# A change to a kernel

A Trainium2 kernel in raw Bass. Each change is traced through the code before it is run; then its result is given, and at the end why.

## The inputs

The reference program's inputs, by name, type and shape:

~~~text
L0_attn_x: float32 [4, 1024, 128]
L0_attn_W1: float32 [128, 256]
L0_attn_b1: float32 [256]
L0_attn_W2: float32 [128, 256]
L0_attn_b2: float32 [256]
L0_attn_conv_w: float32 [256, 4]
L0_attn_conv_b: float32 [256]
L0_attn_A_log: float32 [256, 16]
L0_attn_x_proj_w: float32 [256, 96]
L0_attn_dt_proj_w: float32 [64, 256]
L0_attn_dt_proj_b: float32 [256]
L0_attn_D_skip: float32 [256]
L0_attn_Wo: float32 [256, 128]
L0_attn_bo: float32 [128]
L0_ffn_router_w: float32 [8, 128]
L0_ffn_gate_w: float32 [8, 352, 128]
L0_ffn_up_w: float32 [8, 352, 128]
L0_ffn_down_w: float32 [8, 128, 352]
L0_c: float32 [4, 128]
L0_wmod: float32 [128, 768]
~~~

## The kernel

This version passes the check below. Parts that the changes do not touch are left out, as marked.

~~~python
from contextlib import ExitStack
import concourse.bass as bass
from concourse import mybir
fp32 = mybir.dt.float32
fp32r = mybir.dt.float32r
int32 = mybir.dt.int32
ALU = mybir.AluOpType
ACT = mybir.ActivationFunctionType
AX = mybir.AxisListType
ds = bass.ds
P = 128
BATCH, SEQ, HID = 4, 1024, 128
MLP, NSTATE, DTRANK, CONVK = 256, 16, 64, 4
EXPERTS, INTER, TOPK = 8, 352, 2
NTOK = BATCH * SEQ
HALVES = MLP // P
BANK = 512
CH = SEQ // P
SEG = SEQ // BANK
LN_EPS = 1e-5
PROJ = DTRANK + 2 * NSTATE
GAPS = 2 * NSTATE
RING, DA_SLOTS, C_SLOTS = 4, 4, 2
INNER = [(c * P, min(P, INTER - c * P)) for c in range(-(-INTER // P))]
NIN = len(INNER)
XS_SLOTS = 4
# ... lines 27 to 32 stand in the diff
        eng.wait_ge(signal, count)
def value(eng, count):
    return count if isinstance(count, int) else eng.snap(eng.to_reg(count))
def adaln_kernel(nc, xT_d, w1_d, w2_d, wo_d, xproj_d, dtw_d, alog_d, conv_d, cols_d, bo_d, router_d,
                 gate_d, up_d, down_d, cT_d, wmod_d, outT_d, xs_d, ys_d):
    ctx = ExitStack()
    with ctx:
        def sb(name, shape, dt=fp32):
            return ctx.enter_context(nc.sbuf_tensor(name, shape, dt))
# ... lines 42 to 51 left out
        wo = sb("wo", [P, HALVES, HID])
# ... lines 53 to 67 left out
        before = sb("before", [P, EXPERTS, EXPERTS])
        tile_i = sb("tile_i", [P, ROW_TILES], int32)
        tile_f = sb("tile_f", [P, ROW_TILES])
        rowbase = sb("rowbase", [P, 1])
        xcsq = sb("xcsq", [P, 2, SEQ])
        xc, sq = xcsq[:, 0, :], xcsq[:, 1, :]
        hT = sb("hT", [P, SEQ])
        h2r = sb("h2r", [P, CH, HID])
# ... lines 76 to 85 stand in the diff
        dA = sb("dA", [P, DA_SLOTS, SEQ])
        ring = sb("ring", [P, RING, HALVES, SEQ])
        small = sb("small", [P, 6, CH])
        RW = CH * EXPERTS
        prob = sb("prob", [P, RW])
        stat = sb("stat", [P, 2, CH])
        ahead = sb("ahead", [P, RW * EXPERTS])
        ties = sb("ties", [P, RW * EXPERTS])
        rank = sb("rank", [P, RW])
        chosen = sb("chosen", [P, TOPK, RW])
        both = sb("both", [P, RW])
# ... lines 97 to 106 left out
        pos = sb("pos", [P, TOPK * CH], int32)
        pos_all = sb("pos_all", [P, BATCH, TOPK * CH], int32)
        pos_g = sb("pos_g", [P, TOPK * CH], int32)
        wsel = sb("wsel", [P, BATCH, TOPK * CH])
        past = sb("past", [P, ROW_TILES * EXPERTS])
        expert_f = sb("expert_f", [P, ROW_TILES])
        expert = sb("expert", [P, TILES], int32)
        ubv = ubm[:, :].rearrange("p (a s) -> p a s", a=HALVES)
        ub, ubpad = ubv[:, :, P - CONVK + 1:], ubv[:, :, P - CONVK + 1:P]
        yg = z
        o_sb = sq
        v_sb = z
        e_sb = ubm[:, 0:HALVES * SEQ].rearrange("p (a s) -> p a s", a=HALVES)
# ... lines 120 to 140 stand in the diff
            return psum[:, i * BANK:(i + n) * BANK]
        PY = bank(0, 4)
# ... lines 143 to 153 stand in the diff
        read = {n: sem(f"{n}_read") for n in PIECES}
        READS = {"xproj": 3, "prefix": 2}
        loaded = {n: sem(f"load_{n}") for n in ("c", "attn", "gateup", "down")}
        loaded_x = [sem(f"loaded_x{b}") for b in range(BATCH)]
# ... lines 158 to 160 left out
        sq_ready = [sem(f"sq{k}_ready") for k in range(2)]
# ... lines 162 to 166 left out
        pad_clear, conv_step = ([sem(f"{n}{a}") for a in range(HALVES)] for n in ("pad_clear", "conv_step"))
# ... lines 168 to 171 left out
        b_filled, dbu_ready, c_filled, c_copied, da_ready, scanned, prod_ready, summed = (
            sem(n) for n in ("b_filled", "dbu_ready", "c_filled", "c_copied", "da_ready", "scanned", "prod_ready",
                             "summed"))
        y_out, x1_ready = sem("y_out"), sem("x1_ready")
        route, prob_exp, chosen_ready, pos_ready, table_written, table_cleared, rowstep, wsum, wsel_ready, place, table = (
            sem(n) for n in ("route", "prob_exp", "chosen_ready", "pos_ready", "table_written", "table_cleared", "rowstep",
                             "wsum", "wsel_ready", "place", "table"))
        xs_loaded = [sem(f"xs_loaded{k}") for k in range(XS_SLOTS)]
        xt_filled, xt_read, g_filled, u_filled, tanh_ready, sg_ready, inner_ready, it_filled, it_read, o_filled, o_read = (
            sem(n) for n in ("xt_filled", "xt_read", "g_filled", "u_filled", "tanh_ready", "sg_ready", "inner_ready",
                             "it_filled", "it_read", "o_filled", "o_read"))
        ys_stored = [sem(f"ys_stored{k}") for k in range(XS_SLOTS)]
        pos_back, gathered, mixed, mt_filled, mt_read, stored = (
            sem(n) for n in ("pos_back", "gathered", "mixed", "mt_filled", "mt_read", "stored"))
# ... lines 186 to 189 left out
        def writes(b):
            return 16 * b * TOPK * CH
        def scattered_before(eng, b):
            if isinstance(b, int):
                wait(eng, table_written, writes(b))
            else:
                eng.wait_ge(prod_ready, (b + 1) * NSTATE + 1)
        def each_gap(b, work):
            for gap in range(GAPS):
                work(gap, b)
        def rows(first, inside, last, eng):
            first(0)
# ... lines 202 to 212 stand in the diff
                    for k in range(XS_SLOTS):
                        tile(i * XS_SLOTS + k, k, i)
                combine(b)
                at = until
            if at < rounds - 1:
                with eng.Fori(at, rounds - 1) as i:
                    for k in range(XS_SLOTS):
                        tile(i * XS_SLOTS + k, k, i)
            for k in range(XS_SLOTS + 3):
                tile((rounds - 1) * XS_SLOTS + k, k, rounds - 1)
            combine(BATCH - 1)
        @block.sync
        def _(sp):
            sp.dma_start(cT[:, :], cT_d).then_inc(loaded["c"], 16)
            sp.dma_start(wmod, wmod_d.rearrange("h (k m) -> h k m", k=6)).then_inc(loaded["c"], 16)
            sp.dma_start(bo[:, :], bo_d).then_inc(loaded["c"], 16)
            sp.dma_start(xT[:, 0:SEQ], xT_d[:, 0:SEQ]).then_inc(loaded_x[0], 16)
            sp.dma_start(w1[:, :], w1_d).then_inc(loaded["attn"], 16)
            sp.dma_start(w2[:, :], w2_d).then_inc(loaded["attn"], 16)
            sp.dma_start(wo[:, :, :], wo_d.rearrange("(a p) m -> p a m", p=P)).then_inc(loaded["attn"], 16)
            sp.dma_start(xproj[:, :, :], xproj_d.rearrange("(a p) m -> p a m", p=P)).then_inc(loaded["attn"], 16)
            sp.dma_start(dtw[:, :], dtw_d).then_inc(loaded["attn"], 16)
            sp.dma_start(A[:, :, :], alog_d.rearrange("(a p) m -> p a m", p=P)).then_inc(loaded["attn"], 16)
            sp.dma_start(conv[:, :, :], conv_d.rearrange("(a p) m -> p a m", p=P)).then_inc(loaded["attn"], 16)
            sp.dma_start(cols[:, :, :], cols_d.rearrange("p (k a) -> p k a", k=5)).then_inc(loaded["attn"], 16)
            sp.dma_start(router[:, :], router_d).then_inc(loaded["attn"], 16)
            for b in range(1, BATCH):
# ... lines 240 to 273 stand in the diff
            for k in range(XS_SLOTS):
                sp.wait_ge(ys_stored[k], 16 * (TILES // XS_SLOTS))
        @block.gpsimd
        def _(pool):
# ... lines 278 to 282 left out
            nc.gpsimd.iota(tile_i[:, :], pattern=[[1, ROW_TILES]], base=0, channel_multiplier=0).then_inc(setup, 1)
# ... lines 284 to 288 left out
            nc.gpsimd.affine_select(out=before[:, :, :], in_=before[:, :, :], compare_op=ALU.is_gt, fill=0.0, base=0,
                                    pattern=[[1, EXPERTS], [-1, EXPERTS]], channel_multiplier=0).then_inc(setup, 1)
            def tail(gap, b):
                if gap == 23:
                    row = value(pool, b + 1)
                    pool.wait_ge(table_cleared, 16 * BATCH)
                    pool.wait_ge(pos_ready, row)
                    pool.wait_ge(read["rows"], row)
                if 23 <= gap < 23 + CH:
# ... lines 298 to 304 stand in the diff
            def scan(b, tail_b):
                for n in range(NSTATE):
                    step = b * NSTATE + n
                    pool.wait_ge(scanned, (step + 1) * HALVES)
                    pool.wait_ge(c_copied, (step + 1) * SEG)
                    nc.gpsimd.tensor_tensor(ring[:, n % RING], ring[:, n % RING],
                                            Csb[:, n % C_SLOTS, :].unsqueeze(1).to_broadcast([P, HALVES, SEQ]),
                                            ALU.mult).then_inc(prod_ready, 1)
# ... lines 313 to 317 left out
            for b in range(BATCH):
                pool.wait_ge(table_written, writes(BATCH))
                for k in range(XS_SLOTS):
                    pool.wait_ge(ys_stored[k], 16 * (ROW_TILES // XS_SLOTS) * (b + 1))
                pool.wait_ge(pos_back, b + 1)
# ... lines 323 to 327 left out
        def _(pe):
            def product(out, lhsT, rhs, start=True, stop=True):
                return nc.tensor.matmul(out, lhsT, rhs, start=start, stop=stop)
            def turn(out, block_in, start=True):
                return nc.tensor.matmul(out, block_in, ident[0:block_in.shape[0], 0:block_in.shape[0]],
                                        is_transpose=True, start=start, stop=True, skip_group_check=True)
# ... lines 334 to 339 left out
            def mean(b, k):
                def work():
                    for g in range(SEG):
                        last = product(PF[:, g * BANK:(g + 1) * BANK], mean_w[:, :], xT[:, ds(b * SEQ + g * BANK, BANK)])
                    return last
                fill(f"mean{k}", b, work)
            def var(b, k):
                pe.wait_ge(sq_ready[k], b + 1)
                def work():
                    for c in range(CH):
                        last = product(PF[:, c:c + 1], sq[:, c * P:(c + 1) * P], mean_w[:, 0:1])
                    return last
                fill(f"var{k}", b, work)
            def rstd(b, k):
                pe.wait_ge(rstd_ready[k], b + 1)
                def work():
                    for c in range(CH):
                        last = turn(PF[:, c * P:(c + 1) * P], small[:, 5, c:c + 1].to_broadcast([P, P]))
                    return last
                fill(f"rstd{k}", b, work)
            def from_h(name, b, w, a):
                def work():
                    for g in range(SEG):
                        last = product(PF[:, g * BANK:(g + 1) * BANK], w[:, a * P:(a + 1) * P],
                                       hT[:, g * BANK:(g + 1) * BANK])
# ... lines 365 to 371 stand in the diff
                        for row in range(BATCH):
                            pe.wait_ge(loaded_x[row], 16)
                    mean(b, 0)
# ... lines 375 to 384 left out
                if gap == 19:
                    pe.wait_ge(u_ready, b + 1)
                    def work():
                        for g in range(SEG):
                            for a in range(HALVES):
                                last = product(PF[0:PROJ, g * BANK:(g + 1) * BANK], xproj[:, a, :],
# ... lines 391 to 393 left out
                if gap in (21, 23):
                    a = gap // 2 - 10
                    def work():
                        for g in range(SEG):
                            last = product(PF[:, g * BANK:(g + 1) * BANK], dtw[:, a * P:(a + 1) * P],
                                           xdt[:, g * BANK:(g + 1) * BANK])
# ... lines 400 to 407 stand in the diff
                            last = turn(PF[:, c * P:(c + 1) * P], ysb[:, c, a * P:(a + 1) * P])
                        return last
                    fill(f"yT{a}", b, work)
                if gap == 9:
                    pe.wait_ge(read["yT1"], b + 1)
                    def work():
                        for g in range(SEG):
                            for a in range(HALVES):
                                last = product(PF[:, g * BANK:(g + 1) * BANK], wo[:, a, :],
                                               yg[:, a, g * BANK:(g + 1) * BANK], a == 0, a == HALVES - 1)
                        return last
                    fill("wo", b, work)
                if gap == 11:
                    pe.wait_ge(x1_ready, b + 1)
                    mean(b, 1)
                if gap == 13:
                    var(b, 1)
                if gap == 15:
                    rstd(b, 1)
                if gap == 17:
                    pe.wait_ge(h_ready[1], b + 1)
                    def work():
                        for c in range(CH):
                            last = product(PF[:, c * EXPERTS:(c + 1) * EXPERTS], hT[:, c * P:(c + 1) * P], router[:, :])
                        return last
                    fill("logit", b, work)
                if gap == 18:
                    def work():
                        for c in range(CH):
                            last = turn(PF[:, c * P:(c + 1) * P], hT[:, c * P:(c + 1) * P])
                        return last
                    fill("rows", b, work)
                if gap == 22:
                    pe.wait_ge(chosen_ready, b + 1)
                    def work():
                        product(PF[:, 0:RW], below[:, :], both[:, :])
                        return product(PF[:, BANK:BANK + RW], ones[:, :], both[:, :])
                    fill("prefix", b, work)
            def add_state(b, n):
                pe.wait_ge(prod_ready, b * NSTATE + n + 1)
                for c in range(CH):
                    for a in range(HALVES):
                        last = turn(PYc[:, c, a * P:(a + 1) * P], ring[:, n % RING, a, c * P:(c + 1) * P], start=False)
# ... lines 451 to 492 left out
            for k in range(6):
                last = product(PBC[0][:, k * BATCH:(k + 1) * BATCH], wmod[:, k, :], siluc[:, :])
            last.then_inc(mod_filled, 1)
# ... lines 496 to 498 left out
            each_gap(0, front)
            fill_b(0, 0)
            rows(lambda b: scan(b, None, b + 1), lambda b: scan(b, b - 1, b + 1), lambda b: scan(b, b - 1, None), pe)
# ... lines 502 to 518 stand in the diff
                for c, (i0, w) in enumerate(INNER):
                    last = turn(PI[0:w, c * P:(c + 1) * P], inner[:, par % 2, i0:i0 + w])
                last.then_inc(it_filled, 1)
            def down(k, par):
                e = pe.value_load(expert[0:1, ds(k, 1)], min_val=0, max_val=EXPERTS - 1)
# ... lines 524 to 533 stand in the diff
                    for c in range(CH // SEG):
                        last = turn(PM[:, c * P:(c + 1) * P], mix[:, g * (CH // SEG) + c, :])
                    last.then_inc(mt_filled, 1)
            def tile(k, par, rnd):
                static = isinstance(k, int)
                if not static or k + 1 < TILES:
                    slot = (par + 1) % XS_SLOTS
# ... lines 541 to 547 stand in the diff
                    gate_up(k, par)
# ... lines 549 to 556 stand in the diff
                act.wait_ge(read[f"mean{k}"], b + 1)
                nc.scalar.activation(sq, xc, ACT.Square).then_inc(sq_ready[k], 1)
            def rsqrt_seed(b, k):
                act.wait_ge(read[f"var{k}"], b + 1)
# ... lines 561 to 563 left out
            def modulate(b, k):
                count = value(act, b + 1)
                act.wait_ge(mod_step, MOD_STEPS)
                act.wait_ge(read[f"rstd{k}"], count)
                nc.scalar.activation(hT[:, :], xc, ACT.Identity, scale=mod[:, 3 * k + 1, ds(b, 1)],
                                     bias=mod[:, 3 * k, ds(b, 1)]).then_inc(h_ready[k], 1)
            def front(gap, b):
                par = b % 2
# ... lines 572 to 582 left out
                if gap in (13, 15):
                    a = gap // 2 - 6
                    count = value(act, b + 1)
# ... lines 586 to 612 left out
            def tail(gap, b):
                if gap == 3:
                    act.wait_ge(summed, NSTATE * (b + 1))
                    nc.scalar.copy(ysb[:, :, :].rearrange("p c m -> p (c m)"), PY).then_inc(y_out, 1)
                if gap == 9:
                    count = value(act, b + 1)
                    act.wait_ge(mod_step, MOD_STEPS)
                    act.wait_ge(filled["wo"], count)
                    nc.scalar.activation(o_sb, PF, ACT.Identity, scale=gahalf[:, ds(b, 1)], bias=gabo[:, ds(b, 1)]
                                         ).then_inc(read["wo"], 1)
                if gap == 12:
                    square(b, 1)
                if gap == 14:
                    rsqrt_seed(b, 1)
                if gap == 16:
                    modulate(b, 1)
                if gap == 18:
                    act.wait_ge(route, b * 12 + 2)
                    nc.scalar.activation(prob[:, :], prob[:, :], ACT.Exp).then_inc(prob_exp, 1)
                if gap == 19:
                    act.wait_ge(filled["rows"], b + 1)
                    act.wait_ge(table_cleared, 16 * BATCH)
                    scattered_before(act, b)
                    nc.scalar.copy(h2r[:, :, :].rearrange("p c h -> p (c h)"), PF).then_inc(read["rows"], 1)
# ... lines 637 to 652 left out
            def scan(b, tail_b, front_b):
                for n in range(NSTATE):
                    step = b * NSTATE + n
                    wait(act, prod_ready, step - C_SLOTS + 1)
# ... lines 657 to 666 left out
            nc.scalar.activation(siluc[:, :], cT[:, :], ACT.Silu).then_inc(siluc_ready, 1)
            act.wait_ge(loaded["attn"], 16 * ATTN_LOADS)
            nc.scalar.activation(A[:, :, :], A[:, :, :], ACT.Exp).then_inc(a_exp, 1)
            act.wait_ge(mod_step, MOD_STEPS)
# ... lines 671 to 677 stand in the diff
                    act.wait_ge(g_filled, k + 1)
                    wait(act, sg_ready, k - 1)
                    nc.scalar.activation(th[:, par % 2, :], PG(par)[:, 0:INTER], ACT.Tanh, scale=0.5
                                         ).then_inc(tanh_ready, 1)
                if not static or 0 <= k - 1 < TILES:
                    act.wait_ge(it_filled, k)
                    wait(act, o_filled, k - 2)
                    nc.scalar.copy(innerT[:, (par - 1) % 2, :], PI[:, 0:NIN * P]).then_inc(it_read, 1)
# ... lines 686 to 692 stand in the diff
        def _(dve):
            V = nc.vector
            def center(b, k):
                dve.wait_ge(filled[f"mean{k}"], b + 1)
                V.tensor_tensor(xc, xT[:, ds(b * SEQ, SEQ)], PF, ALU.subtract).then_inc(read[f"mean{k}"], 1)
            def variance(b, k):
                dve.wait_ge(filled[f"var{k}"], b + 1)
                V.tensor_scalar(small[:, 0, :], PF[:, 0:CH], LN_EPS, None, ALU.add).then_inc(read[f"var{k}"], 1)
            def rsqrt(b, k):
                dve.wait_ge(y0_ready[k], b + 1)
                V.tensor_tensor(small[:, 3, :], small[:, 0, :], small[:, 2, :], ALU.mult).then_inc(newton[k], 1)
                dve.wait_ge(newton[k], b * 3 + 1)
                V.tensor_tensor(small[:, 4, :], small[:, 3, :], small[:, 2, :], ALU.mult).then_inc(newton[k], 1)
                dve.wait_ge(newton[k], b * 3 + 2)
                V.tensor_scalar(small[:, 3, :], small[:, 4, :], -0.5, 1.5, ALU.mult, ALU.add).then_inc(newton[k], 1)
                dve.wait_ge(newton[k], b * 3 + 3)
                V.tensor_tensor(small[:, 5, :], small[:, 3, :], small[:, 2, :], ALU.mult).then_inc(rstd_ready[k], 1)
            def normalise(b, k):
                dve.wait_ge(filled[f"rstd{k}"], b + 1)
                V.tensor_tensor(xc, xc, PF, ALU.mult).then_inc(read[f"rstd{k}"], 1)
            def tap(b, a, k):
                if k == 0:
                    wait(dve, filled["wo"], b - 1)
                    V.memset(ubpad[:, a, :], 0.0).then_inc(pad_clear[a], 1)
                    dve.wait_ge(pad_clear[a], b + 1)
                    dve.wait_ge(read[f"u{a}"], b + 1)
                    V.tensor_scalar(z[:, a, :], ub[:, a, 0:SEQ], conv[:, a, 0:1], cols[:, 2, a:a + 1],
                                    ALU.mult, ALU.add).then_inc(conv_step[a], 1)
                else:
                    dve.wait_ge(conv_step[a], b * CONVK + k)
                    V.scalar_tensor_tensor(z[:, a, :], ub[:, a, k:k + SEQ], conv[:, a, k:k + 1], z[:, a, :],
                                           ALU.mult, ALU.add).then_inc(conv_step[a], 1)
            def front(gap, b):
                par = b % 2
                if gap == 2:
# ... lines 728 to 734 stand in the diff
                if gap == 11:
                    tap(b, 0, 0)
                if gap == 13:
# ... lines 738 to 745 left out
                if gap == 19:
                    dve.wait_ge(tanhz_ready, b + 1)
                    V.tensor_scalar(u[:, :, :], u[:, :, :], 0.5, 0.5, ALU.mult, ALU.add).then_inc(u_ready, 1)
                if gap == 20:
                    rows_in = PF[DTRANK:PROJ, :].unsqueeze(1)
                    dve.wait_ge(filled["xproj"], b + 1)
                    V.tensor_copy(bcs[0:2 * NSTATE, ds(par, 1), :], rows_in).then_inc(read["xproj"], 1)
                    dve.wait_ge(read["xproj"], b * 3 + 2)
# ... lines 754 to 774 stand in the diff
            def per_chunk(v):
                return v.unsqueeze(2).to_broadcast([P, CH, EXPERTS])
            def by_expert(v, n=CH):
                return v.rearrange("p (c e) -> p c e", e=EXPERTS)
            def tail(gap, b):
                step = [b * 12]
                def then(ins):
# ... lines 782 to 793 stand in the diff
                    center(b, 1)
                if gap == 14:
                    variance(b, 1)
# ... lines 797 to 800 left out
                if gap == 18:
                    dve.wait_ge(filled["logit"], b + 1)
                    then(V.tensor_copy(prob[:, :], PF[:, 0:RW]))
                    V.reduce_max(stat[:, 0, :], by_expert(prob[:, :]), AX.X).then_inc(read["logit"], 1)
                    dve.wait_ge(read["logit"], b + 1)
# ... lines 806 to 835 left out
            def positions(b):
# ... lines 837 to 863 left out
                then(V.reduce_sum(pos_f[:, :].rearrange("p (j c) -> p j c", j=TOPK),
                                  picked[:, :, :].rearrange("p j (c e) -> p j c e", e=EXPERTS), AX.X))
                scattered_before(dve, b)
                V.tensor_copy(pos[:, :], pos_f[:, :]).then_inc(pos_ready, 1)
                V.tensor_copy(pos_all[:, ds(b, 1), :].squeeze(1), pos_f[:, :]).then_inc(rowstep, 1)
                shape = [P, ROW_TILES, EXPERTS]
                pt = past[:, :].rearrange("p (k e) -> p k e", e=EXPERTS)
                V.tensor_tensor(pt, tile_f[:, :].unsqueeze(2).to_broadcast(shape),
# ... lines 872 to 878 stand in the diff
            def gap_work(gap, tail_b, front_b):
                if front_b is not None:
                    front(gap, front_b)
                if tail_b is not None:
                    tail(gap, tail_b)
            def scan(b, tail_b, front_b):
                dve.wait_ge(du_ready, b + 1)
                for n in range(NSTATE):
                    step = b * NSTATE + n
                    wait(dve, summed, step - RING + 1)
# ... lines 889 to 912 left out
            V.tensor_scalar(modt[:, :, :], gates, -1.0, 0.25, ALU.mult, ALU.max).then_inc(mod_step, 1)
            dve.wait_ge(mod_step, 7)
            V.tensor_tensor(modt[:, :, :], modt[:, :, :], gates, ALU.max).then_inc(mod_step, 1)
            V.tensor_scalar(mod[:, 1:5:3, :], mod[:, 1:5:3, :], 1.0, None, ALU.add).then_inc(mod_step, 1)
            dve.wait_ge(mod_step, 9)
            V.tensor_scalar(gates, gates, 0.0, 2.0, ALU.is_ge, ALU.mult).then_inc(mod_step, 1)
            dve.wait_ge(mod_step, 10)
            V.scalar_tensor_tensor(gates, gates, -1.0, modt[:, :, :], ALU.add, ALU.mult).then_inc(mod_step, 1)
            dve.wait_ge(mod_step, 11)
            V.tensor_scalar(gabo[:, :], mod[:, 2, :], bo[:, 0:1], None, ALU.mult).then_inc(mod_step, 1)
            V.tensor_scalar(gahalf[:, :], mod[:, 2, :], 0.5, None, ALU.mult).then_inc(mod_step, 1)
            dve.wait_ge(loaded["attn"], 16 * ATTN_LOADS)
            for a in range(HALVES):
                V.tensor_scalar(Ddiag[:, a, :], ident[:, :], cols[:, 4, a:a + 1], None, ALU.mult).then_inc(mod_step, 1)
            V.tensor_scalar(b2half[:, :], cols[:, 1, :], 0.5, None, ALU.mult).then_inc(mod_step, 1)
            dve.wait_ge(a_exp, 1)
            V.tensor_scalar(A[:, :, :], A[:, :, :], -1.0, None, ALU.mult).then_inc(mod_step, 1)
# ... lines 930 to 940 stand in the diff
                    turned(k + 1, par + 1)
                if not static or 0 <= k - 3 < TILES:
# ... lines 943 to 949 stand in the diff
                    V.scalar_tensor_tensor(sg[:, par % 2, :], th[:, par % 2, :], 1.0, PG(par)[:, 0:INTER], ALU.add, ALU.mult
                                           ).then_inc(sg_ready, 1)
# ... lines 952 to 958 stand in the diff
                m0 = b * TOPK * CH
                for c in range(CH):
                    V.tensor_scalar(mix[:, c, :], gath[:, 0, c, :], wsel[:, ds(b, 1), c:c + 1].squeeze(1), None, ALU.mult
                                    ).then_inc(mixed, 1)
                    dve.wait_ge(mixed, m0 + 2 * c + 1)
                    V.scalar_tensor_tensor(mix[:, c, :], gath[:, 0, CH + c, :], wsel[:, ds(b, 1), CH + c:CH + c + 1].squeeze(1),
                                           mix[:, c, :], ALU.mult, ALU.add).then_inc(mixed, 1)
                for g in range(SEG):
                    cut = ds(b * SEQ + g * BANK, BANK)
                    dve.wait_ge(mt_filled, b * SEG + g + 1)
# ... lines 969 to 979 stand in the diff
    from concourse import mybir as mb
    from concourse.bass_utils import run_bass_kernel_spmd
    a = {k: np.asarray(v) for k, v in inputs.items()}
    at, ff = "L0_attn_", "L0_ffn_"
    columns = np.stack([a[at + k].reshape(HALVES, P) for k in ("b1", "b2", "conv_b", "dt_proj_b", "D_skip")])
    arrays = {
        "xT": a[at + "x"].reshape(NTOK, HID).T,
# ... lines 987 to 990 left out
        "gate": a[ff + "gate_w"].reshape(EXPERTS * INTER, HID).T,
        "up": a[ff + "up_w"].reshape(EXPERTS * INTER, HID).T,
        "down": a[ff + "down_w"].transpose(0, 2, 1).reshape(EXPERTS * INTER, HID),
        "cT": a["L0_c"].T, "wmod": a["L0_wmod"],
    }
    arrays = {f"in_{k}": np.ascontiguousarray(v) for k, v in arrays.items()}
# ... lines 997 to 1005 stand in the diff
~~~

## The check

Each version is built for the chip and then run in the instruction-level simulator with its race detector on. The run must end, and the outputs must be finite and agree with the reference within bounds. A version can fail by a data race, a semaphore race, a deadlock, NaN or inf, wrong values, a read of memory that it has not written, or a refusal by the build. The simulator fills memory that was never written with NaN and refuses most reads of bytes that still belong to an earlier tile.

## Change 1, to the kernel above

~~~diff
--- before.py
+++ after.py
@@ -27,6 +27,7 @@
 ROW_TILES = -(-(TOPK * SEQ // P + EXPERTS - 1) // XS_SLOTS) * XS_SLOTS
 ROW_SLOTS = ROW_TILES * P
 TILES = BATCH * ROW_TILES
+TAIL_GAP = 4
 COMBINE_LAG = 20
 def wait(eng, signal, count):
     if not (isinstance(count, int) and count <= 0):
@@ -76,10 +77,12 @@
         PADW = SEQ + P
         ubm = sb("ubm", [P, HALVES * PADW])
         z = sb("z", [P, HALVES, SEQ])
-        u = sb("u", [P, HALVES, SEQ])
+        ROWW = HALVES * SEQ
+        stream = sb("stream", [P, ROWW + 2 * 2 * ROWW])
+        u = stream[:, 0:ROWW].rearrange("p (a s) -> p a s", a=HALVES)
+        dd = stream[:, ROWW:].rearrange("p (r k a s) -> p r k a s", r=2, k=2, a=HALVES)
         gate = sb("gate", [P, 2, HALVES, SEQ])
         xdt = sb("xdt", [DTRANK, SEQ])
-        dd = sb("dd", [P, 2, 2, HALVES, SEQ])
         bcs = sb("bcs", [2 * 2 * NSTATE, 2, SEQ], fp32r)
         ysb = sb("ysb", [P, CH, MLP])
         Csb = sb("Csb", [P, C_SLOTS, SEQ])
@@ -120,21 +123,17 @@
         w_sb = ysb[:, :, :].rearrange("p c m -> p (c m)").rearrange("p (a s) -> p a s", a=HALVES)
         lw_sb = xcsq
         wmod = ring[:, 0, 0, 0:6 * P].rearrange("p (k m) -> p k m", k=6)
-        ddf = dd[:, :, :, :, :].rearrange("p r k a s -> p (r k a s)")
-        gate_w = ddf[:, 0:EXPERTS * INTER]
-        up_w = ddf[:, EXPERTS * INTER:2 * EXPERTS * INTER]
+        gate_w = stream[:, 0:EXPERTS * INTER]
+        up_w = stream[:, EXPERTS * INTER:2 * EXPERTS * INTER]
         down_w = ring[:, :, :, :].rearrange("p r a s -> p (r a s)")[:, 0:NIN * EXPERTS * HID].rearrange(
             "p (c m) -> p c m", c=NIN)
         gath = gate[:, :, :, :].rearrange("p r a s -> p r (a s)").rearrange("p r (j h) -> p r j h", h=HID)
-        uf = u[:, :, :].rearrange("p a s -> p (a s)")
-        zf = z[:, :, :].rearrange("p a s -> p (a s)")
-        xs = uf[:, 0:XS_SLOTS * P].rearrange("p (k h) -> p k h", h=P)
-        xsT = uf[:, 512:768].rearrange("p (k h) -> p k h", h=P)
-        ob = uf[:, 768:1280].rearrange("p (k h) -> p k h", h=P)
-        innerT = uf[:, 1280:1280 + 2 * NIN * P].rearrange("p (k h) -> p k h", k=2)
-        th = sq[:, 0:2 * INTER].rearrange("p (k h) -> p k h", k=2)
-        sg = zf[:, 0:2 * INTER].rearrange("p (k h) -> p k h", k=2)
-        inner = zf[:, 1056:1056 + 2 * INTER].rearrange("p (k h) -> p k h", k=2)
+        def tiles_of(area, at, count, width=P):
+            return area[:, at:at + count * width].rearrange("p (k h) -> p k h", k=count)
+        odd = stream[:, 3 * ROWW:]
+        xs, xsT, ob = tiles_of(odd, 0, XS_SLOTS), tiles_of(odd, 4 * P, 2), tiles_of(odd, 6 * P, XS_SLOTS)
+        innerT = tiles_of(odd, 10 * P, 2, NIN * P)
+        th, sg, inner = (tiles_of(ubm, 2 * k * INTER, 2, INTER) for k in range(3))
         mix = xc.rearrange("p (c h) -> p c h", h=HID)
         psum = ctx.enter_context(nc.psum_tensor("psum", [P, 8 * BANK], fp32))
         def bank(i, n=1):
@@ -143,11 +142,9 @@
         PYc = PY.rearrange("p (c m) -> p c m", c=CH)
         PBC = [bank(4), bank(5)]
         PF = bank(6, 2)
-        PX, PI, PO, PM = bank(0), bank(5), bank(6), bank(7)
+        PX, PU, PI, PO, PM = bank(0)[:, 0:P], bank(3), bank(4), bank(5)[:, 0:P], bank(7)
         def PG(k):
             return bank(1 + k % 2)
-        def PU(k):
-            return bank(3 + k % 2)
         PIECES = ["mean0", "var0", "rstd0", "yT0", "yT1", "wo", "u0", "u1", "mean1", "gate0", "gate1", "var1",
                   "rstd1", "logit", "rows", "xproj", "dt0", "dt1", "prefix"]
         filled = {n: sem(f"{n}_filled") for n in PIECES}
@@ -202,11 +199,15 @@
             with eng.Fori(1, BATCH - 1) as b:
                 inside(b)
             last(BATCH - 1)
-        def tile_schedule(eng, tile, combine):
+        def tile_schedule(eng, tile, beside, opened, combine):
             rounds = TILES // XS_SLOTS
-            for k in range(XS_SLOTS):
-                tile(k, k, 0)
-            at = 1
+            at = -(-(GAPS - TAIL_GAP) // 2 // XS_SLOTS)
+            for t in range(at * XS_SLOTS):
+                for gap in (TAIL_GAP + 2 * t, TAIL_GAP + 2 * t + 1):
+                    if gap < GAPS:
+                        beside(gap, BATCH - 1)
+                tile(t, t % XS_SLOTS, t // XS_SLOTS)
+            opened()
             for b in range(BATCH - 1):
                 until = -(-((b + 1) * ROW_TILES + COMBINE_LAG) // XS_SLOTS)
                 with eng.Fori(at, until) as i:
@@ -240,34 +241,42 @@
                 sp.dma_start(xT[:, b * SEQ:(b + 1) * SEQ], xT_d[:, b * SEQ:(b + 1) * SEQ]).then_inc(loaded_x[b], 16)
             sp.wait_ge(zeroed, 1)
             for b in range(BATCH):
-                sp.dma_start(xs_d[b * ROW_SLOTS:(b + 1) * ROW_SLOTS, :].rearrange("(k p) h -> p k h", p=P),
+                table_, at = xs_d[b // (BATCH - 1)], b % (BATCH - 1) * ROW_SLOTS
+                sp.dma_start(table_[at:at + ROW_SLOTS, :].rearrange("(k p) h -> p k h", p=P),
                              h2r[:, 0:1, :].to_broadcast([P, ROW_TILES, HID])).then_inc(table_cleared, 16)
-            sp.wait_ge(summed, BATCH * NSTATE)
-            sp.wait_ge(scanned, BATCH * NSTATE * HALVES)
+            sp.wait_ge(summed, (BATCH - 1) * NSTATE + 1)
             sp.dma_start(gate_w, gate_d).then_inc(loaded["gateup"], 16)
             sp.dma_start(up_w, up_d).then_inc(loaded["gateup"], 16)
+            sp.wait_ge(scanned, BATCH * NSTATE * HALVES)
+            sp.wait_ge(table_written, writes(BATCH - 1))
+            rounds, row_rounds = TILES // XS_SLOTS, ROW_TILES // XS_SLOTS
+            def load(i, k, last_row):
+                if not isinstance(i, int) or i > 0:
+                    sp.wait_ge(xt_filled, i * XS_SLOTS + (k + 1 - XS_SLOTS))
+                first = (BATCH - 1) * ROW_TILES if last_row else 0
+                sp.dma_start(xs[:, k, :], xs_d[int(last_row)][ds((i * XS_SLOTS + k - first) * P, P), :]
+                             ).then_inc(xs_loaded[k], 16)
+            for k in range(XS_SLOTS):
+                load(0, k, False)
+            sp.wait_ge(summed, BATCH * NSTATE)
             for c, (i0, k) in enumerate(INNER):
                 sp.dma_start(down_w[0:k, c, :].rearrange("i (e h) -> i e h", e=EXPERTS),
                              down_d.rearrange("(e i) h -> i e h", e=EXPERTS)[i0:i0 + k, :, :]).then_inc(loaded["down"], 16)
-            sp.wait_ge(table_written, writes(BATCH))
-            sp.wait_ge(read["wo"], BATCH)
-            for k in range(XS_SLOTS):
-                sp.dma_start(xs[:, k, :], xs_d[k * P:(k + 1) * P, :]).then_inc(xs_loaded[k], 16)
-            def load(i, k):
-                sp.wait_ge(xt_filled, i * XS_SLOTS + (k + 1 - XS_SLOTS))
-                sp.dma_start(xs[:, k, :], xs_d[ds((i * XS_SLOTS + k) * P, P), :]).then_inc(xs_loaded[k], 16)
             def store(i, k, b):
                 sp.wait_ge(o_read, i * XS_SLOTS + (k + 1))
                 sp.dma_start(ys_d[b][ds((i * XS_SLOTS + k - b * ROW_TILES) * P, P), :], ob[:, k, :]
                              ).then_inc(ys_stored[k], 16)
             for k in range(XS_SLOTS):
-                load(1, k)
-            rounds = TILES // XS_SLOTS
-            for b in range(BATCH):
-                with sp.Fori(b * ROW_TILES // XS_SLOTS, min((b + 1) * ROW_TILES // XS_SLOTS, rounds - 2)) as i:
+                load(1, k, False)
+            last_load = (BATCH - 1) * row_rounds - 2
+            cuts = sorted({b * row_rounds for b in range(BATCH)} | {last_load, rounds - 2})
+            for first, end in zip(cuts, cuts[1:]):
+                if first == last_load:
+                    sp.wait_ge(table_written, writes(BATCH))
+                with sp.Fori(first, end) as i:
                     for k in range(XS_SLOTS):
-                        load(i + 2, k)
-                        store(i, k, b)
+                        load(i + 2, k, first >= last_load)
+                        store(i, k, first // row_rounds)
             for i in (rounds - 2, rounds - 1):
                 for k in range(XS_SLOTS):
                     store(i, k, BATCH - 1)
@@ -298,7 +307,8 @@
                     c = gap - 23
                     for j in range(TOPK):
                         i = j * CH + c
-                        nc.gpsimd.indirect_dma_start(xs_d, bass.IndirectOffsetOnAxis(ap=pos[:, i:i + 1], axis=0),
+                        table_ = xs_d[int(isinstance(b, int) and b == BATCH - 1)]
+                        nc.gpsimd.indirect_dma_start(table_, bass.IndirectOffsetOnAxis(ap=pos[:, i:i + 1], axis=0),
                                                      h2r[:, c, :], None).then_inc(table_written, 16)
                 if gap == GAPS - 1:
                     pool.wait_ge(table_written, writes(b + 1))
@@ -365,7 +375,7 @@
                     return last
                 fill(f"{name}{a}", b, work)
             def front(gap, b):
-                if gap == 1:
+                if gap == 0:
                     if isinstance(b, int):
                         pe.wait_ge(loaded_x[b], 16)
                     else:
@@ -400,8 +410,8 @@
                         return last
                     fill(f"dt{a}", b, work)
             def tail(gap, b):
-                if gap in (5, 7):
-                    a = gap // 2 - 2
+                if gap in (4, 5):
+                    a = gap - 4
                     pe.wait_ge(y_out, b + 1)
                     def work():
                         for c in range(CH):
@@ -502,17 +512,17 @@
             for n in (NSTATE - 2, NSTATE - 1):
                 add_state(BATCH - 1, n)
             before_fill[0] = (read["prefix"], READS["prefix"] * (BATCH - 1))
-            each_gap(BATCH - 1, tail)
             pe.wait_ge(loaded["gateup"], 32)
             pe.wait_ge(loaded["down"], 16 * NIN)
-            pe.wait_ge(table, 4 * BATCH)
+            pe.wait_ge(table, 4 * (BATCH - 1))
+            pe.wait_ge(y_out, BATCH)
             def gate_up(k, par):
                 e = pe.value_load(expert[0:1, ds(k, 1)], min_val=0, max_val=EXPERTS - 1)
                 pe.wait_ge(xt_read, k + 1)
                 wait(pe, sg_ready, k - 1)
                 product(PG(par)[:, 0:INTER], xsT[:, par % 2, :], gate_w[:, ds(e * INTER, INTER)]).then_inc(g_filled, 1)
-                wait(pe, inner_ready, k - 1)
-                product(PU(par)[:, 0:INTER], xsT[:, par % 2, :], up_w[:, ds(e * INTER, INTER)]).then_inc(u_filled, 1)
+                wait(pe, inner_ready, k)
+                product(PU[:, 0:INTER], xsT[:, par % 2, :], up_w[:, ds(e * INTER, INTER)]).then_inc(u_filled, 1)
             def turn_inner(k, par):
                 pe.wait_ge(inner_ready, k + 1)
                 wait(pe, it_read, k)
@@ -524,10 +534,12 @@
                 pe.wait_ge(it_read, k + 1)
                 wait(pe, o_read, k)
                 for c, (i0, w) in enumerate(INNER):
-                    last = product(PO[:, 0:HID], innerT[0:w, par % 2, c * P:(c + 1) * P],
+                    last = product(PO, innerT[0:w, par % 2, c * P:(c + 1) * P],
                                    down_w[0:w, c, ds(e * HID, HID)], c == 0, c == NIN - 1)
                 last.then_inc(o_filled, 1)
             def combine(b):
+                if b == BATCH - 3:
+                    pe.wait_ge(table, 4 * BATCH)
                 for g in range(SEG):
                     wait(pe, mt_read, b * SEG + g)
                     pe.wait_ge(mixed, (b * SEG + g + 1) * (CH // SEG * TOPK))
@@ -541,7 +553,7 @@
                     extra = 1 if par + 1 == XS_SLOTS else 0
                     pe.wait_ge(xs_loaded[slot], 16 * (rnd + extra + 1))
                     wait(pe, xt_read, k + 1)
-                    turn(PX[:, 0:P], xs[:, slot, :]).then_inc(xt_filled, 1)
+                    turn(PX, xs[:, slot, :]).then_inc(xt_filled, 1)
                 if not static or 0 <= k - 3 < TILES:
                     down(k - 3, par - 3)
                 if not static or k < TILES:
@@ -549,8 +561,8 @@
                 if not static or 0 <= k - 1 < TILES:
                     turn_inner(k - 1, par - 1)
             pe.wait_ge(xs_loaded[0], 16)
-            turn(PX[:, 0:P], xs[:, 0, :]).then_inc(xt_filled, 1)
-            tile_schedule(pe, tile, combine)
+            turn(PX, xs[:, 0, :]).then_inc(xt_filled, 1)
+            tile_schedule(pe, tile, tail, lambda: None, combine)
         @block.scalar
         def _(act):
             def square(b, k):
@@ -671,7 +683,8 @@
             each_gap(0, front)
             decays(0, 0)
             rows(lambda b: scan(b, None, b + 1), lambda b: scan(b, b - 1, b + 1), lambda b: scan(b, b - 1, None), act)
-            each_gap(BATCH - 1, tail)
+            for gap in range(TAIL_GAP):
+                tail(gap, BATCH - 1)
             def tile(k, par, rnd):
                 static = isinstance(k, int)
                 if not static or k < TILES:
@@ -686,7 +699,7 @@
             def send(b):
                 act.wait_ge(mt_read, (b + 1) * SEG)
                 act.dma_start(outT_d[:, b * SEQ:(b + 1) * SEQ], xT[:, b * SEQ:(b + 1) * SEQ]).then_inc(stored, 16)
-            tile_schedule(act, tile, lambda b: send(b - 1) if b else None)
+            tile_schedule(act, tile, tail, lambda: None, lambda b: send(b - 1) if b else None)
             send(BATCH - 1)
             act.wait_ge(stored, 16 * BATCH)
         @block.vector
@@ -728,7 +741,7 @@
                     center(b, 0)
                 if gap == 4:
                     variance(b, 0)
-                if gap == 5:
+                if gap == 6:
                     rsqrt(b, 0)
                 if gap == 7:
                     normalise(b, 0)
@@ -754,21 +767,21 @@
                     V.tensor_tensor(bcs[2 * NSTATE:4 * NSTATE, ds(par, 1), :], rows_in,
                                     bcs[0:2 * NSTATE, ds(par, 1), :].bitcast(fp32), ALU.subtract
                                     ).then_inc(read["xproj"], 1)
-                if gap == 26:
+                if gap == 27:
                     dve.wait_ge(w_ready, b + 1)
                     V.scalar_tensor_tensor(e_sb, w_sb, 1.0, e_sb, ALU.subtract, ALU.subtract).then_inc(lost_ready, 1)
                     dve.wait_ge(lost_ready, b + 1)
                     V.scalar_tensor_tensor(v_sb[:, :, :], v_sb[:, :, :], 0.0, e_sb, ALU.max, ALU.subtract
                                            ).then_inc(softplus_step, 1)
-                if gap == 27:
+                if gap == 28:
                     dve.wait_ge(lw_ready, b + 1)
                     V.scalar_tensor_tensor(lw_sb[:, :, :], w_sb, 1.0, lw_sb[:, :, :], ALU.is_gt, ALU.mult
                                            ).then_inc(softplus_step, 1)
-                if gap == 28:
+                if gap == 29:
                     delta = dd[:, ds(par, 1), 0].squeeze(1)
                     dve.wait_ge(softplus_step, b * 2 + 2)
                     V.tensor_tensor(delta, v_sb[:, :, :], lw_sb[:, :, :], ALU.add).then_inc(delta_ready, 1)
-                if gap == 29:
+                if gap == 30:
                     delta, du = (dd[:, ds(par, 1), i].squeeze(1) for i in range(2))
                     dve.wait_ge(delta_ready, b + 1)
                     V.tensor_tensor(du, delta, u[:, :, :], ALU.mult).then_inc(du_ready, 1)
@@ -782,12 +795,12 @@
                     ins.then_inc(route, 1)
                     step[0] = step[0] + 1
                     dve.wait_ge(route, step[0])
-                if gap in (6, 8):
-                    a = gap // 2 - 3
+                if gap in (5, 6):
+                    a = gap - 5
                     dve.wait_ge(filled[f"yT{a}"], b + 1)
                     V.scalar_tensor_tensor(yg[:, a, :].unsqueeze(1), gate[:, ds(b % 2, 1), a, :], 1.0, PF.unsqueeze(1),
                                            ALU.add, ALU.mult).then_inc(read[f"yT{a}"], 1)
-                if gap == 10:
+                if gap == 11:
                     dve.wait_ge(read["wo"], b + 1)
                     V.tensor_tensor(xT[:, ds(b * SEQ, SEQ)], xT[:, ds(b * SEQ, SEQ)], o_sb, ALU.add).then_inc(x1_ready, 1)
                 if gap == 12:
@@ -872,7 +885,10 @@
                                 ends[:, :].unsqueeze(1).to_broadcast(shape), ALU.is_ge).then_inc(table, 1)
                 dve.wait_ge(table, b * 4 + 1)
                 V.reduce_sum(expert_f[:, :], pt, AX.X).then_inc(table, 1)
-                V.tensor_scalar(rowbase[:, :], rowbase[:, :], float(ROW_SLOTS), None, ALU.add).then_inc(table, 1)
+                if isinstance(b, int) and b == BATCH - 2:
+                    V.memset(rowbase[:, :], 0.0).then_inc(table, 1)
+                else:
+                    V.tensor_scalar(rowbase[:, :], rowbase[:, :], float(ROW_SLOTS), None, ALU.add).then_inc(table, 1)
                 dve.wait_ge(table, b * 4 + 3)
                 V.tensor_scalar(expert[:, ds(b * ROW_TILES, ROW_TILES)], expert_f[:, :], float(EXPERTS - 1), None, ALU.min
                                 ).then_inc(table, 1)
@@ -930,11 +946,10 @@
             dve.wait_ge(mod_step, MOD_STEPS)
             each_gap(0, front)
             rows(lambda b: scan(b, None, b + 1), lambda b: scan(b, b - 1, b + 1), lambda b: scan(b, b - 1, None), dve)
-            each_gap(BATCH - 1, tail)
             def turned(k, par):
                 dve.wait_ge(xt_filled, k + 1)
                 wait(dve, u_filled, k - 1)
-                V.tensor_copy(xsT[:, par % 2, :], PX[:, 0:P]).then_inc(xt_read, 1)
+                V.tensor_copy(xsT[:, par % 2, :], PX).then_inc(xt_read, 1)
             def tile(k, par, rnd):
                 static = isinstance(k, int)
                 if not static or k + 1 < TILES:
@@ -943,7 +958,7 @@
                     slot = (par - 3) % XS_SLOTS
                     dve.wait_ge(o_filled, k - 2)
                     wait(dve, ys_stored[slot], 16 * (rnd + (-1 if par < 3 else 0)))
-                    V.tensor_copy(ob[:, slot, :], PO[:, 0:HID]).then_inc(o_read, 1)
+                    V.tensor_copy(ob[:, slot, :], PO).then_inc(o_read, 1)
                 if not static or k < TILES:
                     dve.wait_ge(tanh_ready, k + 1)
                     wait(dve, inner_ready, k - 1)
@@ -952,7 +967,7 @@
                     dve.wait_ge(sg_ready, k + 1)
                     dve.wait_ge(u_filled, k + 1)
                     wait(dve, it_filled, k - 1)
-                    V.tensor_tensor(inner[:, par % 2, :], sg[:, par % 2, :], PU(par)[:, 0:INTER], ALU.mult).then_inc(inner_ready, 1)
+                    V.tensor_tensor(inner[:, par % 2, :], sg[:, par % 2, :], PU[:, 0:INTER], ALU.mult).then_inc(inner_ready, 1)
             def combine(b):
                 dve.wait_ge(gathered, 16 * TOPK * CH * (b + 1))
                 wait(dve, mt_filled, b * SEG)
@@ -969,11 +984,11 @@
                     V.scalar_tensor_tensor(xT[:, cut], PM, mod[:, 5, ds(b, 1)], xT[:, cut], ALU.mult, ALU.add
                                            ).then_inc(mt_read, 1)
                 if b + 1 < BATCH:
-                    V.tensor_scalar(pos_g[:, :], pos_all[:, b + 1, :], float(-(b + 1) * ROW_SLOTS), None, ALU.add
+                    V.tensor_scalar(pos_g[:, :], pos_all[:, b + 1, :], float(-((b + 1) % (BATCH - 1)) * ROW_SLOTS), None, ALU.add
                                     ).then_inc(pos_back, 1)
-            V.tensor_copy(pos_g[:, :], pos_all[:, 0, :]).then_inc(pos_back, 1)
             turned(0, 0)
-            tile_schedule(dve, tile, combine)
+            tile_schedule(dve, tile, tail, lambda: V.tensor_copy(pos_g[:, :], pos_all[:, 0, :]).then_inc(pos_back, 1),
+                          combine)
 def kernel(**inputs):
     import numpy as np
     import concourse.bacc as bacc
@@ -997,9 +1012,10 @@
     nc = bacc.Bacc("TRN2", target_bir_lowering=False, num_devices=1)
     args = [nc.dram_tensor(k, v.shape, mb.dt.from_np(v.dtype), kind="ExternalInput").ap() for k, v in arrays.items()]
     out = nc.dram_tensor("out_T", (HID, NTOK), mb.dt.float32, kind="ExternalOutput").ap()
-    token_table = nc.dram_tensor("token_table", (BATCH * ROW_SLOTS, HID), mb.dt.float32, kind="Internal").ap()
+    token_tables = [nc.dram_tensor(f"token_table{k}", (n * ROW_SLOTS, HID), mb.dt.float32, kind="Internal").ap()
+                    for k, n in enumerate((BATCH - 1, 1))]
     result_tables = [nc.dram_tensor(f"result_table{b}", (ROW_SLOTS, HID), mb.dt.float32, kind="Internal").ap()
                      for b in range(BATCH)]
-    adaln_kernel(nc, *args, out, token_table, result_tables)
+    adaln_kernel(nc, *args, out, token_tables, result_tables)
     r = run_bass_kernel_spmd(nc, [arrays], core_ids=[0])
     return np.ascontiguousarray(np.asarray(r.results[0]["out_T"]).T).reshape(BATCH, SEQ, HID)
~~~

### Trace

1. Inventory, in diff order.
- Constant `TAIL_GAP`.
- `u` and `dd` merge into `stream`. `gate_w`/`up_w` start at its column 0, and `xs`, `xsT`, `ob`, `innerT` sit in `odd`. `th`, `sg`, `inner` move to `ubm`.
- PSUM: PX 0, PG 1/2, PU only 3, PI 4, PO 5, PM 7.
- `tile_schedule` interleaves `beside` (the last tail) with tiles, then calls `opened`.
- sync: split token table, earlier weight and `xs` loads, new `cuts` loops.
- pool: the scatter picks a table.
- PE: mean0 at gap 0, yT at gaps 4/5, new waits on `table`, `y_out`, `inner_ready`.
- ACT: gaps 0..3, then the schedule.
- DVE: shifted gaps, `rowbase` memset, `pos_g` offset, `opened`.
- Host: two token tables.

2. Layout of `stream`. ROWW = 2048, so the width is 10240, the same as u + dd before. u is 0:2048, dd slot 0 is 2048:6144, dd slot 1 is 6144:10240. `gate_w` is 0:2816 and `up_w` 2816:5632, so both end inside slot 0. `odd` starts at 6144: xs 0:512, xsT 512:768, ob 768:1280, innerT 1280:2048. These are disjoint. th/sg/inner take 0:2112 of `ubm`, which is 2304 wide.

3. Is `summed` >= 3*16+1 = 49 enough for loading over u and slot 0? Batch 3 has par 1, so its delta/du are in slot 1. Batch 2 (slot 0) has scanned fully before its last product. The du read of u is DVE gap 30 of the preceding scan, before any `scanned` of batch 3. The Ddiag use of u is left out; `add_state` uses `start=False`, so it fits an opening product that precedes step 0 on PE, where matmuls complete in order. Nothing printed contradicts the load.

4. Is slot 1 free when xs is loaded? `sp.wait_ge(scanned, BATCH * NSTATE * HALVES)` is 128, all scans. Delta feeds dA and du feeds the input, both before the scan. `down_w` overlays ring and still waits for `summed` 64. The removed `read["wo"]` wait stood before the xs loads into u, when sg/inner lay in z. No sync load now lands there, and sg/inner have left z.

5. Who last uses `ubm` before th? The last printed use is `e_sb` in front(3), DVE gap 27 during scan 2. Tail 3 touches ysb, z, xc, sq, hT and h2r in the printed lines. Some tail lines are left out.

6. PSUM overlap. Tail 3 fills only PF, banks 6/7; tiles use 0..5. Bank 0 belongs to PY until ACT copies it, and `pe.wait_ge(y_out, BATCH)` stands before the first `turn(PX, ...)`. ACT runs gaps 0..3, which holds that copy, before its schedule, so there is no cycle. PBC is drained because the last `add_state` follows prod_ready 64, itself after c_copied and scanned. PM (bank 7) is first written after `mixed`, which DVE raises after the whole tail.

7. Single PU: tile k overwrites bank 3 after `wait(pe, inner_ready, k)`, the read of tile k-1. For k=0 it is skipped, for k=5 it needs 5, which DVE tile 4 gives. `turn_inner(k-1)` comes after `gate_up(k)` and needs the same count. PI reads 384 columns on all partitions, while the last chunk writes 96; bank 4 was a broadcast bank with older values, and `down` reads only 0:w.

8. Schedule arithmetic. -28//2 = -14, //4 = -4, so at = 4: tiles 0..15, with gaps 4..31 beside tiles 0..13. The loops run to 11, 17, 23; 23 equals rounds-1, so the final seven tiles start at 92. Static tile 4 has par 0, rnd 1: PE slot 1 waits xs_loaded 32, right. DVE handles tile 1 with a `ys_stored` count of 0; tile 7 (par 3) waits 16 for slot 0, right.

9. Can the interleave deadlock? PE gap 5 (yT1) needs DVE gap 5, and both precede tile 0. PE gap 9 needs DVE gap 6. PE gap 11 needs DVE's `x1_ready` at gap 11, before which DVE needs PE work only up to tile 2, already issued. Gap 12 center, square, 13 var, 14, 15, 16, 17 follow one another. Prefix at PE 22 precedes positions. Every engine uses the same order, and tile k needs items of tiles k or earlier.

10. Does x1 moving to DVE gap 11, behind `tap(b,0,0)`, lose the guard on z, which wo reads as yg? `front(gap, front_b)` runs before `tail`. During scan(s), front is s+1 and tail s-1, so front b meets tail b-2. `wait(dve, filled["wo"], b - 1)` is exactly that tail's wo. The guard is explicit. o_sb in sq stays until ACT's square at gap 12, which waits for center after x1.

11. Front/tail order in PF. DVE runs center 2, variance 4, yT0 5, rsqrt 6, yT1 6, normalise 7. PE's rstd0 gap is left out. The old DVE order (yT0 6, normalise 7, yT1 8) forces it between old yT0 at 5 and old yT1 at 7, so about gap 6; the new order yT0, yT1, rstd0 matches DVE. mean0 at gap 0 still follows the same previous fill.

12. Softplus shift: w_sb (ysb) is last read at DVE gap 28 in step 14. ACT rewrites ysb after all 16 sums of that batch, which need step 15's scans. delta at 29 precedes step 15, and du at 30 precedes the next scan's `du_ready` wait. ACT's preamble `decays(0, 0)` suggests one-step lookahead, needing delta only at step 15; its loop is left out.

13. Tables. Clears go to table 0 offsets 0, 3072, 6144 and table 1 offset 0. `rowbase` becomes 0 after positions(2), called with int 2 in the last scan; it is still a `table` increment, so +3 holds. Tail 3 on pool has an int b and takes table 1. `pos_g` subtracts 3072, 6144, then 0 for b+1 = 1, 2, 3.

14. sync loops: cuts 0,6,12,16,18,22. Loads i+2 reach 17 (tile 71) before 16; from 16 the table is 1 with 72 subtracted, after `table_written` 1024. Stores use first//6 = 0,1,2,2,3. The wait at 768 cannot be met by batch 3 scatters, since pool waits writes(3) at gap 31 of tail 2.

15. expert: PE waits table 12, and combine(1) after tile 67 waits 16, before column 72 is read. pos_back comes from `opened`, after the tail's gate reads, so gath is safe.

16. Weighing: no fault follows from the printed lines. The riskiest new access is the early weight load over u and dd slot 0, closed by `sp.wait_ge(summed, (BATCH - 1) * NSTATE + 1)`. What remains open is unseen code, chiefly the Ddiag reads and the ACT lookahead. The forecast is a pass.

Verdict before the run: it passes the check (chance of passing: 82 in 100).

### Result

The version passed the check.

## Why change 1 passed

A near version failed with a data race:

~~~text
PsumBankConflict: PSUM bank conflict (core 0): DVE READ(psum) and the earlier PE WRITE(psum) both use PSUM bank 0, partitions 0-31, and nothing orders them: the earlier instruction is PE instruction #1696 and engine DVE is only synchronized with PE instructions through #1693.
Prior Instruction I-3495 :  PE Matmult out=[dt.float32@psum_set+256:[[4096, 128], [1, 128]]] in=[dt.float32@ring_set:R[PE_tmp_3493][[8192, 96], [1, 128]], dt.float32@stream_set+7680:[[10240, 96], [1, 128]]] start_tensor_calc=False stop_tensor_calc=True tile_size=(128, 128) tile_position=(0, 0)  update:S[o_filled]++1
[cut]
~~~

From that version to this one:

~~~diff
--- before.py
+++ after.py
@@ -143,9 +143,7 @@
         PBC = [bank(4), bank(5)]
         PF = bank(6, 2)
-        PX, PO, PI, PM = bank(0)[:, 0:P], bank(0)[:, 2 * P:3 * P], bank(5), bank(7)
+        PX, PU, PI, PO, PM = bank(0)[:, 0:P], bank(3), bank(4), bank(5)[:, 0:P], bank(7)
         def PG(k):
             return bank(1 + k % 2)
-        def PU(k):
-            return bank(3 + k % 2)
         PIECES = ["mean0", "var0", "rstd0", "yT0", "yT1", "wo", "u0", "u1", "mean1", "gate0", "gate1", "var1",
                   "rstd1", "logit", "rows", "xproj", "dt0", "dt1", "prefix"]
@@ -524,6 +522,6 @@
                 wait(pe, sg_ready, k - 1)
                 product(PG(par)[:, 0:INTER], xsT[:, par % 2, :], gate_w[:, ds(e * INTER, INTER)]).then_inc(g_filled, 1)
-                wait(pe, inner_ready, k - 1)
-                product(PU(par)[:, 0:INTER], xsT[:, par % 2, :], up_w[:, ds(e * INTER, INTER)]).then_inc(u_filled, 1)
+                wait(pe, inner_ready, k)
+                product(PU[:, 0:INTER], xsT[:, par % 2, :], up_w[:, ds(e * INTER, INTER)]).then_inc(u_filled, 1)
             def turn_inner(k, par):
                 pe.wait_ge(inner_ready, k + 1)
@@ -970,5 +968,5 @@
                     dve.wait_ge(u_filled, k + 1)
                     wait(dve, it_filled, k - 1)
-                    V.tensor_tensor(inner[:, par % 2, :], sg[:, par % 2, :], PU(par)[:, 0:INTER], ALU.mult).then_inc(inner_ready, 1)
+                    V.tensor_tensor(inner[:, par % 2, :], sg[:, par % 2, :], PU[:, 0:INTER], ALU.mult).then_inc(inner_ready, 1)
             def combine(b):
                 dve.wait_ge(gathered, 16 * TOPK * CH * (b + 1))
~~~

The easiest place to break was PSUM, where the tile stage must fit beside the last tail's `PF` in banks 6 and 7.

The near version put `PX` and `PO` both in bank 0. DVE's `V.tensor_copy(xsT[:, par % 2, :], PX)` waits for `xt_filled` and, before it reuses `xsT`, for the `u_filled` of an earlier tile. PE, after `turn(PX, ...)`, goes on to `down(k - 3)`. That call waits for `it_read` and `o_read`, neither of which says that PX has been read.

The message names the PE write at column 256, updating `o_filled`, as #1696, with DVE synchronized through #1693. `down` issues NIN = 3 matmuls, so #1693 is likely the turn and the DVE read likely the PX copy; the message does not name the read. The columns are disjoint, yet the checker refuses by bank. The Trainium skill's PSUM page states the same rule by bank and quadrant.

This version has `PX, PU, PI, PO, PM = bank(0)[:, 0:P], bank(3), bank(4), bank(5)[:, 0:P], bank(7)`, so bank 0 holds only PX among the tile buffers, and `wait(pe, xt_read, k + 1)` guards its rewrite. Bank 5 is freed by using one PU bank and moving PI to bank 4. `wait(pe, inner_ready, k)` replaces `k - 1` and holds tile k's PU write until tile k-1 has been read.

The trace in hindsight. The forecast was right. Steps 6 and 7 decided it: they place the tile buffers apart from `PF` and check the single PU with `inner_ready`. They never tested the pair PX and PO against each other, which is what the near run shows to be the sharp edge. Step 16 named the weight load over u and dd slot 0 as riskiest instead. One sentence of step 4 is false: of z and u it says "No sync load now lands there", yet `gate_w` is `stream[:, 0:EXPERTS * INTER]` and covers u at 0:2048, as steps 2 and 16 say; that load rests on the `summed` wait of step 3. Steps 3, 5, 11 and 12 rested partly on left-out lines (the Ddiag product, parts of the tail, PE's rstd0 gap, the ACT lookahead). The pass settles those doubts for the simulator on this input; a chip was not run.

To carry over. When PSUM tiles are repacked to free banks, list for each bank every PE write and every other engine's read, and find the semaphore that orders each pair even where the columns are disjoint. When two alternating banks become one, check that the reuse wait moves from `k - 1` to `k`.
